# State-space, cross-attention and butterfly feed-forward layer over four time steps

A Trainium2 kernel in Tile, and a series of changes to it. Each change is traced through the code, then its result is given.

The kernel first builds four state-space taps in `gt`, block-diagonal keys in `kbd`, values in `vsb`, and the dense up and down matrices `wup` and `wdn` from butterfly factors, with temporary tiles in the `prep` pool. The generator `_prepare` is stepped together with `front(0, ...)`; afterwards each `feed_forward` of 128 tokens is stepped together with the `front` of the next 128, if there is one. `front` normalizes, applies the taps, runs attention over 77 keys in 16 heads and normalizes again, passing PSUM tiles through the two slots of tag `f`; `feed_forward` uses tag `h` and the accumulators `y0` to `y3`. Matmuls and transposes run on the tensor engine, evictions on the vector and scalar engines, and some products and sums on GpSimd. No line waits by hand: the build derives every wait from the tiles that instructions read and write, and a tile's slot passes on only when all users of the earlier tile are done.

## The inputs

The reference program's inputs, by name, type and shape:

~~~text
x: float32 [4, 2048, 512]
ctx_1024: float32 [4, 77, 512]
L0_attn_log_dt: float32 [64]
L0_attn_log_Lambda_real: float32 [64]
L0_attn_Lambda_imag: float32 [64]
L0_attn_V: complex64 [64, 64]
L0_attn_Vinv: complex64 [64, 64]
L0_xattn_Wq: float32 [512, 512]
L0_xattn_Wk: float32 [512, 512]
L0_xattn_Wv: float32 [512, 512]
L0_xattn_Wo: float32 [512, 512]
L0_ffn_W_exp: float32 [512, 2048]
L0_ffn_b_exp: float32 [2048]
L0_ffn_up_weights: float32 [11, 1024, 2, 2]
L0_ffn_up_bias: float32 [2048]
L0_ffn_down_weights: float32 [11, 1024, 2, 2]
L0_ffn_W_con: float32 [2048, 512]
L0_ffn_b_con: float32 [512]
L0_ffn_down_bias: float32 [512]
~~~

## The kernel

This version passes the check below.

~~~python
import math
from contextlib import ExitStack
import numpy as np
import concourse.bass as bass
import concourse.tile as tile
from concourse import mybir
from concourse.masks import make_identity
from concourse._compat import with_exitstack
F32 = mybir.dt.float32
I32 = mybir.dt.int32
AF = mybir.ActivationFunctionType
ALU = mybir.AluOpType
AX = mybir.AxisListType
P = 128
T, B, D = 4, 2048, 512
NS = 64
NK, NH, DH = 77, 16, 32
HID = 2048
NC = D // P
NB = HID // P
NU = B // P
HC = D + 1
LOW = 7
HIGH = 4
LN_EPS = 1e-5
MAGIC = 12582912.0
def _f32(v):
    return float(np.float32(v))
def _split(v, bits, n):
    out = []
    for _ in range(n - 1):
        m, e = math.frexp(v)
        s = math.ldexp(math.trunc(m * 2.0 ** bits), e - bits)
        out.append(s)
        v -= s
    return out + [_f32(v)]
def _exp(nc, pool, out, x, n):
    k = pool.tile([NS, n], F32, tag=f"exp_k{n}", name="exp_k")
    r = pool.tile([NS, n], F32, tag=f"exp_r{n}", name="exp_r")
    p = pool.tile([NS, n], F32, tag=f"exp_p{n}", name="exp_p")
    ki = pool.tile([NS, n], I32, tag=f"exp_i{n}", name="exp_i")
    nc.vector.tensor_scalar(k, x, 1.0 / math.log(2.0), MAGIC, ALU.mult, ALU.add)
    nc.vector.tensor_scalar(k, k, -MAGIC, None, ALU.add)
    nc.vector.tensor_scalar(k, k, -126.0, 127.0, ALU.max, ALU.min)
    hi, lo = _split(math.log(2.0), 12, 2)
    nc.vector.scalar_tensor_tensor(r, k, -hi, x, ALU.mult, ALU.add)
    nc.vector.scalar_tensor_tensor(r, k, -lo, r, ALU.mult, ALU.add)
    nc.vector.tensor_scalar(p, r, 1.0 / math.factorial(8), None, ALU.mult)
    for i in range(7, 0, -1):
        nc.vector.scalar_tensor_tensor(p, p, 1.0 / math.factorial(i), r, ALU.add, ALU.mult)
    nc.vector.tensor_scalar(k, k, 127.0, 8388608.0, ALU.add, ALU.mult)
    nc.vector.tensor_copy(ki, k)
    nc.vector.scalar_tensor_tensor(out, p, 1.0, ki.bitcast(F32), ALU.add, ALU.mult)
def _recurrence_taps(nc, pool, psum, ssm_vec, ssm_vt, ssm_vinv, gt):
    vec = pool.tile([NS, 3], F32, name="vec")
    vt = pool.tile([NS, 3, NS], F32, name="vt")
    pz = pool.tile([NS, 2, 2 * NS], F32, tag="pz", bufs=2, name="pz")
    nc.sync.dma_start(out=vec, in_=ssm_vec)
    nc.sync.dma_start(out=vt[:, 0:2, :], in_=ssm_vt)
    nc.sync.dma_start(out=pz, in_=ssm_vinv)
    e = pool.tile([NS, 2], F32, name="e")
    _exp(nc, pool, e, vec[:, 0:2], 2)
    dt = e[:, 0:1]
    th = pool.tile([NS, 2], F32, name="th")
    nc.vector.tensor_tensor(th[:, 0:1], e[:, 1:2], dt, ALU.mult)
    nc.vector.tensor_scalar(th[:, 0:1], th[:, 0:1], -1.0, None, ALU.mult)
    nc.vector.tensor_tensor(th[:, 1:2], vec[:, 2:3], dt, ALU.mult)
    mag = pool.tile([NS, 1], F32, name="mag")
    _exp(nc, pool, mag, th[:, 0:1], 1)
    k = pool.tile([NS, 1], F32, name="k")
    r = pool.tile([NS, 2], F32, name="r")
    nc.vector.tensor_scalar(k, th[:, 1:2], 0.5 / math.pi, MAGIC, ALU.mult, ALU.add)
    nc.vector.tensor_scalar(k, k, -MAGIC, None, ALU.add)
    prev = th[:, 1:2]
    for c in _split(2.0 * math.pi, 8, 5):
        nc.vector.scalar_tensor_tensor(r[:, 0:1], k, -c, prev, ALU.mult, ALU.add)
        prev = r[:, 0:1]
    nc.vector.tensor_scalar(r[:, 0:1], r[:, 0:1], -3.1415925, 3.1415925, ALU.max, ALU.min)
    nc.vector.tensor_scalar(r[:, 1:2], r[:, 0:1], 0.5, None, ALU.mult)
    sn = pool.tile([NS, 2], F32, name="sn")
    nc.scalar.activation(sn, r, AF.Sin)
    az = pool.tile([NS, 2], F32, name="az")
    nc.vector.tensor_tensor(az[:, 0:1], sn[:, 1:2], sn[:, 1:2], ALU.mult)
    nc.vector.tensor_scalar(az[:, 0:1], az[:, 0:1], -2.0, 1.0, ALU.mult, ALU.add)
    nc.vector.tensor_tensor(az[:, 0:1], az[:, 0:1], mag, ALU.mult)
    nc.vector.tensor_tensor(az[:, 1:2], sn[:, 0:1], mag, ALU.mult)
    nc.vector.tensor_scalar(vt[:, 2, :], vt[:, 1, :], -1.0, None, ALU.mult)
    nc.vector.tensor_scalar(pz, pz, dt, None, ALU.mult)
    nc.gpsimd.memset(gt, 0.0)
    for j in range(T):
        ps = psum.tile([P, 512], F32, tag="f", name="ps_g")
        nc.tensor.matmul(ps[:, 0:NS], lhsT=pz[:, 0, :], rhs=vt[:, 0, :], start=True, stop=False)
        nc.tensor.matmul(ps[:, 0:NS], lhsT=pz[:, 1, :], rhs=vt[:, 2, :], start=False, stop=True)
        for h in range(2):
            if j + h < T:
                q = slice(h * NS, (h + 1) * NS)
                nc.vector.tensor_scalar(gt[q, j + h, :], ps[q, 0:NS], 2.0, None, ALU.mult)
        if j == T - 1:
            break
        rr = psum.tile([P, 512], F32, tag="f", name="ps_rr")[0:NS, 0 : 2 * NS]
        ri = psum.tile([P, 512], F32, tag="f", name="ps_ri")[0:NS, 0 : 2 * NS]
        nc.tensor.matmul(rr, lhsT=vt[:, 0, :], rhs=pz[:, 0, :], start=True, stop=False)
        nc.tensor.matmul(rr, lhsT=vt[:, 2, :], rhs=pz[:, 1, :], start=False, stop=True)
        nc.tensor.matmul(ri, lhsT=vt[:, 0, :], rhs=pz[:, 1, :], start=True, stop=False)
        nc.tensor.matmul(ri, lhsT=vt[:, 1, :], rhs=pz[:, 0, :], start=False, stop=True)
        nxt = pool.tile([NS, 2, 2 * NS], F32, tag="pz", bufs=2, name="pz_next")
        ti = pool.tile([NS, 2, 2 * NS], F32, tag="ti", name="ti")
        nc.vector.tensor_scalar(ti[:, 0, :], ri, az[:, 1:2], None, ALU.mult)
        nc.vector.scalar_tensor_tensor(nxt[:, 0, :], rr, az[:, 0:1], ti[:, 0, :], ALU.mult, ALU.subtract)
        nc.vector.tensor_scalar(ti[:, 1, :], rr, az[:, 1:2], None, ALU.mult)
        nc.vector.scalar_tensor_tensor(nxt[:, 1, :], ri, az[:, 0:1], ti[:, 1, :], ALU.mult, ALU.add)
        pz = nxt
def _keys_values(nc, psum, ctx_t, wk_t, wv_t, kbd, vsb, room):
    wk = room[:, 0, :].rearrange("p (c e) -> p c e", c=NC)
    wv = room[:, 1, :].rearrange("p (c e) -> p c e", c=NC)
    ct = room[:, 2, 0 : NC * T * NK].rearrange("p (c k) -> p c k", c=NC)
    nc.sync.dma_start(out=ct, in_=ctx_t.rearrange("(c p) k -> p c k", p=P))
    nc.sync.dma_start(out=wk, in_=wk_t.rearrange("(c p) e -> p c e", p=P))
    nc.sync.dma_start(out=wv, in_=wv_t.rearrange("(c p) e -> p c e", p=P))
    nc.gpsimd.memset(kbd, 0.0)
    for g in range(NC):
        ps = psum.tile([P, 512], F32, tag="h", name="ps_k")
        for c in range(NC):
            nc.tensor.matmul(ps[:, 0 : T * NK], lhsT=wk[:, c, g * P : (g + 1) * P], rhs=ct[:, c, :],
                             start=c == 0, stop=c == NC - 1)
        for j in range(4):
            q = slice(j * DH, (j + 1) * DH)
            nc.vector.tensor_copy(kbd[q, :, g, j * NK : (j + 1) * NK],
                                  ps[q, 0 : T * NK].rearrange("p (b k) -> p b k", b=T))
    for b in range(T):
        ps = psum.tile([P, 512], F32, tag="h", name="ps_v")
        for c in range(NC):
            nc.tensor.matmul(ps[0:NK, :], lhsT=ct[:, c, b * NK : (b + 1) * NK], rhs=wv[:, c, :],
                             start=c == 0, stop=c == NC - 1)
        nc.scalar.copy(vsb[:, b, :], ps[0:NK, :])
def _low_products(nc, low, transposed):
    e, off = low[:, 0 : 2 * NB], 2 * NB
    for s in range(1, LOW):
        n = 2 ** s
        w = low[:, off : off + NB * 2 * n]
        off += NB * 2 * n
        if transposed:
            v, old = w.rearrange("p (x c) -> p x c", c=2), e.unsqueeze(2).to_broadcast([P, NB * n, 2])
        else:
            v = w.rearrange("p (b r x) -> p b r x", b=NB, r=2)
            old = e.rearrange("p (b x) -> p b x", b=NB).unsqueeze(2).to_broadcast([P, NB, 2, n])
        nc.gpsimd.tensor_tensor(v, v, old, ALU.mult)
        e = w
    return e.rearrange("p (b x) -> p b x", b=NB)
def _high_products(nc, pool, high, by_end):
    e = None
    for q in range(HIGH):
        n = 2 ** q
        h = NB // (2 * n)
        new = pool.tile([P, NB, 2 * n], F32, tag=f"hp{q}", name=f"hp{q}")
        if by_end and q == HIGH - 1:
            v = new.rearrange("p (t l) (h f g) -> p h f g t l", h=h, f=2, t=2)
        else:
            v = new.rearrange("p (h f g) (t l) -> p h f g t l", h=h, f=2, t=2)
        for f in range(2):
            for to in range(2):
                c = high[:, q, :, 2 * to + f].rearrange("p (h l) -> p h l", h=h)
                if q == 0:
                    nc.gpsimd.tensor_copy(v[:, :, f, 0, to, :], c)
                    continue
                old = e.rearrange("p (h f g) l -> p h f g l", h=h, f=2)
                for i in range(h):
                    nc.gpsimd.tensor_tensor(v[:, i, f, :, to, :], old[:, i, f],
                                            c[:, i, :].unsqueeze(1).to_broadcast([P, n, n]), ALU.mult)
        e = new
    return e
def _regrouped(nc, pool, scratch, e, name):
    nc.sync.dma_start(out=scratch.rearrange("(b j) k -> j b k", j=P), in_=e)
    out = pool.tile([P, NB, NB], F32, tag="hp", bufs=2, name=name)
    nc.sync.dma_start(out=out, in_=scratch.rearrange("(p m) k -> p m k", m=NB))
    return out
def _prepare(nc, pool, banks, dram, ident, wexp_t, up_low, up_high, up_bias, dn_low, dn_high, wcon, wup, wdn, bias):
    sub = P // NB
    rows = dram.tile([HID, D], F32, name="rows_up")
    rows_dn = dram.tile([HID, D], F32, name="rows_dn")
    brow = dram.tile([2, HID], F32, name="brow")
    hscr = [dram.tile([HID, NB], F32, name=f"hscr{i}") for i in range(2)]
    t = wdn
    mask = pool.tile([P, sub], F32, name="mask")
    nc.vector.tensor_reduce(mask, ident.rearrange("p (b i) -> p i b", i=sub), AX.X, ALU.add)
    def evict(i, out, ps):
        if i % 2:
            nc.scalar.copy(out, ps)
        else:
            nc.vector.tensor_copy(out, ps)
    def diagonal(hp, m):
        bd = pool.tile([P, NB, sub], F32, tag="bd", bufs=3, name="bd")
        nc.gpsimd.tensor_tensor(bd, hp[:, m, :].unsqueeze(2).to_broadcast([P, NB, sub]),
                                mask.unsqueeze(1).to_broadcast([P, NB, sub]), ALU.mult)
        return bd.rearrange("p b i -> p (b i)")
    low = pool.tile([P, NB * 2 * (P - 1)], F32, tag="lowc", name="low_up")
    high = pool.tile([P, HIGH, NB // 2, 4], F32, tag="highc", bufs=2, name="high_up")
    ub = pool.tile([P, NB], F32, name="ub")
    b1 = pool.tile([P, NB], F32, name="b1")
    b2 = pool.tile([P, NB], F32, name="b2")
    nc.sync.dma_start(out=low, in_=up_low)
    nc.sync.dma_start(out=high, in_=up_high)
    nc.sync.dma_start(out=ub, in_=up_bias)
    src = wexp_t.rearrange("(b p) d -> p b d", p=P)
    nc.sync.dma_start(out=b1, in_=src[:, :, D])
    for i in range(4):
        nc.sync.dma_start(out=t[:, 4 * i : 4 * i + 4, :], in_=src[:, 4 * i : 4 * i + 4, 0:D])
    yield
    e = _low_products(nc, low, False)
    hp = _regrouped(nc, pool, hscr[0], _high_products(nc, pool, high, False), "hp_up")
    yield
    pb = banks()
    for b in range(NB):
        ps = banks()
        nc.tensor.matmul(ps, lhsT=e[:, b, :], rhs=t[:, b, :], start=True, stop=True)
        nc.tensor.matmul(pb[:, b : b + 1], lhsT=e[:, b, :], rhs=b1[:, b : b + 1], start=True, stop=True)
        evict(b, t[:, b, :], ps)
        nc.sync.dma_start(out=rows[b * P : (b + 1) * P, :], in_=t[:, b, :])
        if b % 4 == 3:
            yield
    nc.vector.tensor_copy(b1, pb[:, 0:NB])
    nc.sync.dma_start(out=brow[0, :].rearrange("(b p) -> p b", p=P), in_=b1)
    nc.sync.dma_start(out=b2, in_=brow[0, :].rearrange("(p m) -> p m", m=NB))
    back = rows.rearrange("(p m) d -> p m d", m=NB)
    for i in range(4):
        nc.sync.dma_start(out=t[:, 4 * i : 4 * i + 4, :], in_=back[:, 4 * i : 4 * i + 4, :])
    high = pool.tile([P, HIGH, NB // 2, 4], F32, tag="highc", bufs=2, name="high_dn")
    nc.sync.dma_start(out=high, in_=dn_high)
    yield
    hp_dn = _regrouped(nc, pool, hscr[1], _high_products(nc, pool, high, True), "hp_dn")
    low = pool.tile([P, NB * 2 * (P - 1)], F32, tag="lowc", name="low_dn")
    nc.sync.dma_start(out=low, in_=dn_low)
    e = _low_products(nc, low, True)
    yield
    pb = banks()
    for m in range(NB):
        bd = diagonal(hp, m)
        ps = banks().rearrange("p (c k) -> p c k", c=NC)
        for c in range(NC):
            nc.tensor.matmul(ps[:, c, :], lhsT=t[:, m, c * P : (c + 1) * P], rhs=bd, start=True, stop=True)
        nc.tensor.matmul(pb[:, m : m + 1], lhsT=bd, rhs=b2[:, m : m + 1], start=True, stop=True)
        evict(m, wup.rearrange("p c (k m) -> p m c k", m=NB)[:, m], ps)
        if m % 4 == 3:
            yield
    nc.vector.tensor_copy(b2, pb[:, 0:NB])
    nc.sync.dma_start(out=brow[1, :].rearrange("(p m) -> p m", m=NB), in_=b2)
    nc.sync.dma_start(out=b1, in_=brow[1, :].rearrange("(b p) -> p b", p=P))
    nc.vector.tensor_tensor(bias, b1, ub, ALU.add)
    src = wcon.rearrange("(p m) d -> p m d", m=NB)
    for i in range(4):
        nc.sync.dma_start(out=t[:, 4 * i : 4 * i + 4, :], in_=src[:, 4 * i : 4 * i + 4, :])
    yield
    for m in range(NB):
        ps = banks()
        nc.tensor.matmul(ps, lhsT=diagonal(hp_dn, m), rhs=t[:, m, :], start=True, stop=True)
        evict(m, t[:, m, :], ps)
        nc.sync.dma_start(out=rows_dn.rearrange("(p m) d -> p m d", m=NB)[:, m, :], in_=t[:, m, :])
        if m % 4 == 3:
            yield
    src = rows_dn.rearrange("(b p) d -> p b d", p=P)
    for i in range(4):
        nc.sync.dma_start(out=t[:, 4 * i : 4 * i + 4, :], in_=src[:, 4 * i : 4 * i + 4, :])
    yield
    for b in range(NB):
        ps = banks()
        nc.tensor.matmul(ps, lhsT=e[:, b, :], rhs=t[:, b, :], start=True, stop=True)
        evict(b, wdn[:, b, :], ps)
        if b % 4 == 3:
            yield
@with_exitstack
def kernel_body(ctx: ExitStack, tc: tile.TileContext, x, ctx_t, ssm_vec, ssm_vt, ssm_vinv, wq_t, wk_t, wv_t,
                        wo_t, wexp_t, up_low, up_high, up_bias, dn_low, dn_high, wcon, b_con, down_bias, out):
    nc = tc.nc
    const = ctx.enter_context(tc.tile_pool(name="const", bufs=1))
    xpool = ctx.enter_context(tc.tile_pool(name="x", bufs=2))
    work = ctx.enter_context(tc.tile_pool(name="work", bufs=2))
    small = ctx.enter_context(tc.tile_pool(name="small", bufs=2))
    dram = ctx.enter_context(tc.tile_pool(name="dram", bufs=1, space=bass.MemoryType.DRAM))
    psum = ctx.enter_context(tc.tile_pool(name="psum", bufs=2, space=bass.MemoryType.PSUM))
    psum_y = ctx.enter_context(tc.tile_pool(name="psum_y", bufs=1, space=bass.MemoryType.PSUM))
    ident = const.tile([P, P], F32, name="ident")
    gt = const.tile([P, T, NS], F32, name="gt")
    kbd = const.tile([P, T, NC, 4 * NK], F32, name="kbd")
    vsb = const.tile([NK, T, D], F32, name="vsb")
    wq = const.tile([P, NC, D], F32, name="wq")
    wo = const.tile([P, NC, D], F32, name="wo")
    wup = const.tile([P, NC, HID], F32, name="wup")
    wdn = const.tile([P, NB, D], F32, name="wdn")
    hbias = const.tile([P, NB], F32, name="hbias")
    ybias = const.tile([P, D], F32, name="ybias")
    make_identity(nc, ident)
    def load_x(u):
        xt = xpool.tile([P, T, D], F32, tag="xt", name=f"xt{u}")
        nc.sync.dma_start(out=xt, in_=x[:, u * P : (u + 1) * P, :].rearrange("t p d -> p t d"))
        return xt
    def norm_stats(xt):
        st = small.tile([P, T, 6], F32, tag="st", name="st")
        mv = small.tile([P, T, 2], F32, tag="mv", name="mv")
        for t in range(T):
            nc.vector.bn_stats(st[:, t, :], xt[:, t, :])
            nc.vector.bn_aggr(mv[:, t, :], st[:, t, :])
        v = small.tile([P, T], F32, tag="v", name="v")
        vi = small.tile([P, T], I32, tag="vi", name="vi")
        y = small.tile([P, T], F32, tag="y", name="y")
        w = small.tile([P, T], F32, tag="w", name="w")
        nc.vector.tensor_scalar(v, mv[:, :, 1], LN_EPS, None, ALU.add)
        nc.vector.tensor_scalar(vi, v.bitcast(I32), 1, None, ALU.logical_shift_right)
        nc.vector.tensor_scalar(y.bitcast(I32), vi, -1.0, 1597463007.0, ALU.mult, ALU.add)
        nc.vector.tensor_scalar(v, v, -0.5, None, ALU.mult)
        for _ in range(3):
            nc.vector.tensor_tensor(w, y, v, ALU.mult)
            nc.vector.tensor_tensor(w, w, y, ALU.mult)
            nc.vector.scalar_tensor_tensor(y, w, 1.5, y, ALU.add, ALU.mult)
        return mv, y
    def norm_step(xt, mv, y, t, xnt):
        xn = work.tile([P, D], F32, tag="xn", name="xn")
        nc.vector.tensor_scalar(xn, xt[:, t, :], mv[:, t, 0:1], y[:, t : t + 1], ALU.subtract, ALU.mult)
        ps = psum.tile([P, NC, P], F32, tag="f", name="ps_t")
        for c in range(NC):
            nc.tensor.transpose(ps[:, c, :], xn[:, c * P : (c + 1) * P], ident)
        nc.scalar.copy(xnt[:, :, t, :], ps)
    def normed(xt, res):
        mv, y = norm_stats(xt)
        xnt = work.tile([P, NC, T, P], F32, tag="xnt", bufs=2, name="xnt")
        for t in range(T):
            norm_step(xt, mv, y, t, xnt)
            yield
        res.append(xnt)
    def normed_pairs(xt, res):
        mv, y = norm_stats(xt)
        xpt = work.tile([P, T // 2, D // NS, P], F32, tag="xnt", bufs=2, name="xpt")
        for i in range(T // 2):
            xn = work.tile([P, D // NS, 2, NS], F32, tag="xp", bufs=1, name="xp")
            for k in range(2):
                t = 2 * i + k
                nc.vector.tensor_scalar(xn[:, :, k, :], xt[:, t, :].rearrange("p (f n) -> p f n", n=NS),
                                        mv[:, t, 0:1], y[:, t : t + 1], ALU.subtract, ALU.mult)
            for h in range(2):
                ps = psum.tile([P, NC, P], F32, tag="f", name="ps_t")
                for f in range(NC):
                    nc.tensor.transpose(ps[:, f, :], xn[:, NC * h + f, :, :].rearrange("p k n -> p (k n)"), ident)
                nc.scalar.copy(xpt[:, i, NC * h : NC * h + NC, :], ps)
            yield
            yield
        res.append(xpt)
    def front(u, xt, res):
        got = []
        yield from normed_pairs(xt, got)
        xpt = got.pop()
        for c in range(NC):
            ps = psum.tile([P, T, P], F32, tag="f", name="ps_s")
            for f in range(P // NS):
                for i in range(T // 2):
                    nc.tensor.matmul(ps[:, 2 * i : T, f * NS : (f + 1) * NS], lhsT=xpt[:, i, c * (P // NS) + f, :],
                                     rhs=gt[:, 0 : T - 2 * i, :], start=i == 0, stop=i == T // 2 - 1)
            xc = xt[:, :, c * P : (c + 1) * P]
            nc.vector.tensor_tensor(xc, ps, xc, ALU.add)
            yield
        yield from normed(xt, got)
        xnt = got.pop()
        qt = work.tile([P, NC, T, P], F32, tag="qt", bufs=1, name="qt")
        for g in range(NC):
            ps = psum.tile([P, T, P], F32, tag="f", name="ps_q")
            for c in range(NC):
                nc.tensor.matmul(ps, lhsT=wq[:, c, g * P : (g + 1) * P], rhs=xnt[:, c, :, :],
                                 start=c == 0, stop=c == NC - 1)
            nc.scalar.copy(qt[:, g, :, :], ps)
            yield
        probs = [None] * T
        for t in range(T + 1):
            if t < T:
                pr = work.tile([P, NH, NK], F32, tag="pr", name="pr")
                for g in range(NC):
                    ps = psum.tile([P, 512], F32, tag="f", name="ps_sc")
                    nc.tensor.matmul(ps[:, 0 : 4 * NK], lhsT=qt[:, g, t, :], rhs=kbd[:, t, g, :], start=True, stop=True)
                    sc = ps[:, 0 : 4 * NK].rearrange("p (j k) -> p j k", j=4)
                    mx = small.tile([P, 4], F32, tag="mx", bufs=4, name="mx")
                    pg = pr[:, 4 * g : 4 * g + 4, :]
                    nc.vector.tensor_reduce(mx, sc, AX.X, ALU.max)
                    nc.vector.tensor_tensor(pg, sc, mx.unsqueeze(2).to_broadcast([P, 4, NK]), ALU.subtract)
                    nc.scalar.activation(pg, pg, AF.Exp, scale=1.0 / math.sqrt(DH))
                sm = small.tile([P, NH], F32, tag="sm", name="sm")
                nc.vector.tensor_reduce(sm, pr, AX.X, ALU.add)
                nc.vector.reciprocal(sm, sm)
                nc.gpsimd.tensor_tensor(pr, pr, sm.unsqueeze(2).to_broadcast([P, NH, NK]), ALU.mult)
                probs[t] = pr
                yield
            if t == 0:
                continue
            pr, tt = probs[t - 1], t - 1
            po = psum.tile([P, NC, P], F32, tag="f", name="ps_o")
            for g in range(NC):
                pt_ps = psum.tile([P, 4, P], F32, tag="f", name="ps_pt")
                for j in range(4):
                    nc.tensor.transpose(pt_ps[0:NK, j, :], pr[:, 4 * g + j, :], ident)
                pt = work.tile([NK, 4, P], F32, tag="pt", bufs=3, name="pt")
                if g % 2:
                    nc.scalar.copy(pt, pt_ps[0:NK])
                else:
                    nc.vector.tensor_copy(pt, pt_ps[0:NK])
                for j in range(4):
                    h = 4 * g + j
                    nc.tensor.matmul(po[j * DH : (j + 1) * DH, g, :], lhsT=vsb[:, tt, h * DH : (h + 1) * DH],
                                     rhs=pt[:, j, :], start=True, stop=True, tile_position=(0, j * DH))
            ot = work.tile([P, NC, P], F32, tag="ot", name="ot")
            nc.vector.tensor_copy(ot, po)
            yield
            ps = psum.tile([P, D], F32, tag="f", name="ps_w")
            for g in range(NC):
                nc.tensor.matmul(ps, lhsT=ot[:, g, :], rhs=wo[:, g, :], start=g == 0, stop=g == NC - 1)
            nc.vector.tensor_tensor(xt[:, tt, :], ps, xt[:, tt, :], ALU.add)
            yield
        yield from normed(xt, got)
        nc.gpsimd.tensor_tensor(xt, xt, ybias.unsqueeze(1).to_broadcast([P, T, D]), ALU.add)
        res.append((u, xt, got.pop()))
    def feed_forward(u, xt, xnt, other):
        acc = [psum_y.tile([P, D], F32, tag=f"y{t}", name=f"ps_y{t}") for t in range(T)]
        def down(b, ht):
            for t in range(T):
                nc.tensor.matmul(acc[t], lhsT=ht[:, t, :], rhs=wdn[:, b, :], start=b == 0, stop=b == NB - 1)
        ht = None
        for b in range(NB):
            ps = psum.tile([P, T, P], F32, tag="h", name="ps_h")
            for c in range(NC):
                nc.tensor.matmul(ps, lhsT=wup[:, c, b * P : (b + 1) * P], rhs=xnt[:, c, :, :],
                                 start=c == 0, stop=c == NC - 1)
            if ht is not None:
                down(b - 1, ht)
            ht = ffn.tile([P, T, P], F32, tag="ht", bufs=3, name="ht")
            nc.scalar.activation(ht, ps, AF.Gelu, bias=hbias[:, b : b + 1])
            for _ in range(2):
                next(other, None)
        down(NB - 1, ht)
        for t in range(T):
            yo = ffn.tile([P, D], F32, tag="yo", name="yo")
            nc.vector.tensor_tensor(yo, acc[t], xt[:, t, :], ALU.add)
            nc.sync.dma_start(out=out[t, u * P : (u + 1) * P, :], in_=yo)
        for _ in other:
            pass
    turn = [0]
    def banks():
        turn[0] = (turn[0] + 1) % (T + 2)
        if turn[0] < T:
            return psum_y.tile([P, D], F32, tag=f"y{turn[0]}", name="ps_p")
        return psum.tile([P, D], F32, tag="h", name="ps_p")
    xts = {0: load_x(0)}
    ready = []
    with tc.tile_pool(name="prep", bufs=1) as pool:
        _recurrence_taps(nc, pool, psum, ssm_vec, ssm_vt, ssm_vinv, gt)
        prep = _prepare(nc, pool, banks, dram, ident, wexp_t, up_low, up_high, up_bias, dn_low, dn_high, wcon,
                        wup, wdn, hbias)
        next(prep)
        _keys_values(nc, psum, ctx_t, wk_t, wv_t, kbd, vsb, wup)
        nc.sync.dma_start(out=wq, in_=wq_t.rearrange("(c p) e -> p c e", p=P))
        nc.sync.dma_start(out=wo, in_=wo_t.rearrange("(c p) e -> p c e", p=P))
        db = wup[:, 3, 0:D]
        nc.sync.dma_start(out=ybias, in_=b_con.partition_broadcast(P))
        nc.sync.dma_start(out=db, in_=down_bias.partition_broadcast(P))
        nc.gpsimd.tensor_tensor(ybias, ybias, db, ALU.add)
        xts[1] = load_x(1)
        first = front(0, xts.pop(0), ready)
        for _ in prep:
            next(first, None)
        for _ in first:
            pass
    ffn = ctx.enter_context(tc.tile_pool(name="ffn", bufs=2))
    for u in range(NU):
        other = front(u + 1, xts.pop(u + 1), ready) if u + 1 < NU else iter(())
        feed_forward(*ready.pop(0), other)
        if u + 2 < NU:
            xts[u + 2] = load_x(u + 2)
def _low_coefs(w, transposed):
    part = np.arange(P)
    out = []
    order = range(LOW - 1, -1, -1) if transposed else range(LOW)
    for s in order:
        n = 2 ** s
        ws = w[s].reshape(NB, P // (2 * n), n, 2, 2)
        bit = (part >> s) & 1
        if transposed:
            got = ws[:, :, part & (n - 1)]
            got = got[:, :, part, bit]
            got = got.transpose(2, 0, 1, 3)
        else:
            got = ws[:, part >> (s + 1)]
            got = got.transpose(1, 4, 0, 3, 2)[part, bit]
        out.append(got.reshape(P, -1))
    return np.ascontiguousarray(np.concatenate(out, axis=1))
def _high_coefs(w):
    return np.ascontiguousarray(w[LOW:].reshape(HIGH, NB // 2, P, 4).transpose(2, 0, 1, 3))
def _layout(i):
    i = {k: np.asarray(v) for k, v in i.items()}
    v = np.ascontiguousarray(i["L0_attn_V"]).view(np.float32).reshape(NS, NS, 2)
    vinv = np.ascontiguousarray(i["L0_attn_Vinv"]).view(np.float32).reshape(NS, NS, 2).transpose(0, 2, 1)
    up, dn = i["L0_ffn_up_weights"], i["L0_ffn_down_weights"]
    arrays = {
        "x": i["x"],
        "ctx_t": i["ctx_1024"].transpose(2, 0, 1).reshape(D, T * NK),
        "ssm_vec": np.stack([i["L0_attn_log_dt"], i["L0_attn_log_Lambda_real"], i["L0_attn_Lambda_imag"]], axis=1),
        "ssm_vt": v.transpose(1, 2, 0),
        "ssm_vinv": np.concatenate([vinv, vinv], axis=2),
        "wq_t": i["L0_xattn_Wq"].T,
        "wk_t": i["L0_xattn_Wk"].T,
        "wv_t": i["L0_xattn_Wv"].T,
        "wo_t": i["L0_xattn_Wo"].T,
        "wexp_t": np.concatenate([i["L0_ffn_W_exp"].T, i["L0_ffn_b_exp"][:, None]], axis=1),
        "up_low": _low_coefs(up, False),
        "up_high": _high_coefs(up),
        "up_bias": i["L0_ffn_up_bias"].reshape(NB, P).T,
        "dn_low": _low_coefs(dn, True),
        "dn_high": _high_coefs(dn),
        "wcon": i["L0_ffn_W_con"],
        "b_con": i["L0_ffn_b_con"],
        "down_bias": i["L0_ffn_down_bias"],
    }
    return {k: np.ascontiguousarray(a) for k, a in arrays.items()}
def kernel(**inputs):
    import concourse.bacc as _bacc
    from concourse.bass_utils import run_bass_kernel_spmd as _run
    nc = _bacc.Bacc("TRN2", target_bir_lowering=False, num_devices=1)
    arrays, args = {}, []
    for name, a in _layout(inputs).items():
        arrays[f"in_{name}"] = a
        args.append(nc.dram_tensor(f"in_{name}", a.shape, mybir.dt.from_np(a.dtype), kind="ExternalInput").ap())
    args.append(nc.dram_tensor("out_0", (T, B, D), F32, kind="ExternalOutput").ap())
    with tile.TileContext(nc) as tc:
        kernel_body(tc, *args)
    r = _run(nc, [arrays], core_ids=[0])
    return r.results[0]["out_0"]
~~~

## The check

Each version is built for the chip and then run in the instruction-level simulator with its race detector on. The run must end, and the outputs must be finite and agree with the reference within bounds. A version can fail by a data race (a PSUM bank conflict among them), a semaphore race, a deadlock, NaN or inf, wrong values, a read of memory that it has not written, or a refusal by the build. The simulator fills memory that was never written with NaN and refuses most reads of bytes that still belong to an earlier tile. Tile gives a tile its slot at its first write; tiles of one tag take their slots in the order in which the code first writes them, while other ready work may be reordered; a deadlock over slots is found when the kernel is built.

## Change 1, to the kernel above

~~~diff
--- before.py
+++ after.py
@@ -189,7 +189,7 @@
         else:
             nc.vector.tensor_copy(out, ps)
     def diagonal(hp, m):
-        bd = pool.tile([P, NB, sub], F32, tag="bd", bufs=3, name="bd")
+        bd = pool.tile([P, NB, sub], F32, tag="bd", bufs=2, name="bd")
         nc.gpsimd.tensor_tensor(bd, hp[:, m, :].unsqueeze(2).to_broadcast([P, NB, sub]),
                                 mask.unsqueeze(1).to_broadcast([P, NB, sub]), ALU.mult)
         return bd.rearrange("p b i -> p (b i)")
@@ -393,7 +393,7 @@
                 pt_ps = psum.tile([P, 4, P], F32, tag="f", name="ps_pt")
                 for j in range(4):
                     nc.tensor.transpose(pt_ps[0:NK, j, :], pr[:, 4 * g + j, :], ident)
-                pt = work.tile([NK, 4, P], F32, tag="pt", bufs=3, name="pt")
+                pt = work.tile([NK, 4, P], F32, tag="pt", name="pt")
                 if g % 2:
                     nc.scalar.copy(pt, pt_ps[0:NK])
                 else:
~~~

The change cuts the buffers of `bd` in `diagonal` from three to two, and drops `bufs=3` from `pt`, which then takes the two of the `work` pool. Two things are to be checked: whether each `bd` slot is rewritten only after all matmuls reading its earlier tile have finished, and whether each `pt` slot is refilled only after the `po` matmuls of group `g - 2` have read it.

`banks()` deals tags in a ring of six: `y1`, `y2`, `y3`, `h`, `h`, `y0`. The first `pb` is call 1 and its loop takes calls 2 to 17, so the second `pb` is call 18 and holds `y0`, which has one buffer. In the `diagonal(hp, m)` loop, `ps` is call 19 + m, so `m = 5` and `m = 11` also draw `y0`. `pb` leaves `y0` only after `nc.vector.tensor_copy(b2, pb[:, 0:NB])`, which needs a column matmul from all sixteen `bd` tiles.

The `ps` matmuls of `m = 5` wait for `y0`, so its `bd` keeps one slot. The other serves 6 to 10, then `m = 11` takes it and keeps it, queued for `y0` behind 5. The `bd` of `m = 12` has no slot, column 12 of `pb` is never written, the copy into `b2` never runs, and `y0` is never freed. The circle is closed.

For `pt`, the `po` matmuls of group `g - 2` need nothing from group `g`, so two slots turn over. The deadlock lies in `bd`.

Verdict: it deadlocks.

Result: the version deadlocked.

~~~text
DeadlockException: Deadlock detected!
Tile xt2_2104 (needed by I-2105, InstDMACopy from kernel.py::294) is waiting for a slot of tag 'xt' of pool 'x' (bufs=2); all of that tag's slots are held by xt0_89, xt1_311.
Tile ps_p_625 (needed by I-626, InstMatmult from kernel.py::240) is waiting for a slot of tag 'y0' of pool 'psum_y' (bufs=1); all of that tag's slots are held by ps_p_571.
Tile bd_730 (needed by I-731, InstTensorTensor from kernel.py::193) is waiting for a slot of tag 'bd' (without tag= or offset=, a tile's tag is its name) of pool 'prep' (bufs=2); all of that tag's slots are held by bd_623, bd_713.
If the tiles on a line above must be live at the same time, raise bufs= for their tag or give some of them another tag.
  line 526, in kernel: with tile.TileContext(nc) as tc:
~~~

## Change 2, to the kernel above

~~~diff
--- before.py
+++ after.py
@@ -119,7 +119,7 @@
     nc.sync.dma_start(out=wv, in_=wv_t.rearrange("(c p) e -> p c e", p=P))
     nc.gpsimd.memset(kbd, 0.0)
     for g in range(NC):
-        ps = psum.tile([P, 512], F32, tag="h", name="ps_k")
+        ps = psum.tile([P, 512], F32, tag="a", name="ps_k")
         for c in range(NC):
             nc.tensor.matmul(ps[:, 0 : T * NK], lhsT=wk[:, c, g * P : (g + 1) * P], rhs=ct[:, c, :],
                              start=c == 0, stop=c == NC - 1)
~~~

The change gives the `ps_k` tiles in `_keys_values` a tag of their own, `a`, in the `psum` pool in place of the shared tag `h`. Two things are to be checked: whether the slots of tags `f`, `h` and `a` in `psum` and of `y0` to `y3` in `psum_y` together fit the PSUM banks, and whether each `ps_k` slot is reused only after its copies into `kbd`.

Pool `psum` is opened with `bufs=2`, and each of its tiles holds 512 fp32 per partition, 2 KiB, which is one bank. Tag `f` serves the taps and `front`: two banks. Tag `h` is still used by `ps_v`, `ps_h` and the `ps_p` tiles of `banks()`: two banks. The new tag `a` names no `bufs`, so it takes two more. `psum` stays open for the whole of `kernel_body`, so these six banks are reserved throughout, although `ps_k` lives only inside `_keys_values`.

Pool `psum_y` has `bufs=1` and four tags, `y0` to `y3`, of one bank each: four banks, 8 KiB. The Trainium skill's page "PSUM — Partial Sum Buffer" gives eight banks of 2 KiB per partition. Six from eight leaves two, and `psum_y` needs four.

On reuse, the four `ps_k` tiles would alternate over two slots, with `g = 2` waiting for the four copies of `g = 0` into `kbd`. That order is sound, but the build stops at placing `psum_y`.

Verdict: the build refuses it.

Result: the version was refused by the build.

~~~text
ValueError: Not enough space for pool "psum_y" with 8 kb per partition, max_allocated=0 in MemoryType.PSUM. There was 2 banks left
  Pool allocated at kernel.py:280
  line 527, in kernel: kernel_body(tc, *args)
~~~

## Change 3, to the kernel above

~~~diff
--- before.py
+++ after.py
@@ -393,7 +393,7 @@
                 pt_ps = psum.tile([P, 4, P], F32, tag="f", name="ps_pt")
                 for j in range(4):
                     nc.tensor.transpose(pt_ps[0:NK, j, :], pr[:, 4 * g + j, :], ident)
-                pt = work.tile([NK, 4, P], F32, tag="pt", bufs=3, name="pt")
+                pt = work.tile([NK, 4, P], F32, tag="pt", name="pt")
                 if g % 2:
                     nc.scalar.copy(pt, pt_ps[0:NK])
                 else:
~~~

The change removes `bufs=3` from the `pt` tile in `front`, so that `pt` takes the two buffers of the `work` pool. Two things are to be checked: whether the copy into `pt` for group `g` waits for the four matmuls that read group `g - 2`, and whether `pt_ps` and `po` can still take and free the two slots of tag `f` without a cycle of waits.

Each `pt` has one writer, a scalar or vector copy from `pt_ps[0:NK]`, and four readers, the matmuls into `po` with `rhs=pt[:, j, :]`. With two slots, group 2 takes the slot of group 0 and group 3 that of group 1; the next `tt` continues the rotation. A slot passes on only when all four matmuls on the earlier tile are done, so the copy of group `g` waits for group `g - 2`.

In tag `f` the order of first writes for one `tt` is `pt_ps` of group 0, `po`, `pt_ps` of groups 1 to 3, then `ps_w`. `po` is first written by a matmul of group 0 and keeps one slot until `nc.vector.tensor_copy(ot, po)`; the other slot carries the later `pt_ps` tiles one after another. A `pt_ps` held back by a full `pt` waits on matmuls of group `g - 2`, whose inputs `pt` and `vsb` are already written and whose `po` already has its slot. They need no further slot, so every wait points to earlier work and no cycle forms.

Verdict: it passes the check.

Result: the version passed the check.

## Change 4, to the kernel above

~~~diff
--- before.py
+++ after.py
@@ -92,9 +92,8 @@
         nc.tensor.matmul(ps[:, 0:NS], lhsT=pz[:, 0, :], rhs=vt[:, 0, :], start=True, stop=False)
         nc.tensor.matmul(ps[:, 0:NS], lhsT=pz[:, 1, :], rhs=vt[:, 2, :], start=False, stop=True)
         for h in range(2):
-            if j + h < T:
-                q = slice(h * NS, (h + 1) * NS)
-                nc.vector.tensor_scalar(gt[q, j + h, :], ps[q, 0:NS], 2.0, None, ALU.mult)
+            q = slice(h * NS, (h + 1) * NS)
+            nc.vector.tensor_scalar(gt[q, j, q], ps[q, 0:NS], 2.0, None, ALU.mult)
         if j == T - 1:
             break
         rr = psum.tile([P, 512], F32, tag="f", name="ps_rr")[0:NS, 0 : 2 * NS]
@@ -279,7 +278,7 @@
     psum = ctx.enter_context(tc.tile_pool(name="psum", bufs=2, space=bass.MemoryType.PSUM))
     psum_y = ctx.enter_context(tc.tile_pool(name="psum_y", bufs=1, space=bass.MemoryType.PSUM))
     ident = const.tile([P, P], F32, name="ident")
-    gt = const.tile([P, T, NS], F32, name="gt")
+    gt = const.tile([P, T, P], F32, name="gt")
     kbd = const.tile([P, T, NC, 4 * NK], F32, name="kbd")
     vsb = const.tile([NK, T, D], F32, name="vsb")
     wq = const.tile([P, NC, D], F32, name="wq")
@@ -326,33 +325,15 @@
             norm_step(xt, mv, y, t, xnt)
             yield
         res.append(xnt)
-    def normed_pairs(xt, res):
-        mv, y = norm_stats(xt)
-        xpt = work.tile([P, T // 2, D // NS, P], F32, tag="xnt", bufs=2, name="xpt")
-        for i in range(T // 2):
-            xn = work.tile([P, D // NS, 2, NS], F32, tag="xp", bufs=1, name="xp")
-            for k in range(2):
-                t = 2 * i + k
-                nc.vector.tensor_scalar(xn[:, :, k, :], xt[:, t, :].rearrange("p (f n) -> p f n", n=NS),
-                                        mv[:, t, 0:1], y[:, t : t + 1], ALU.subtract, ALU.mult)
-            for h in range(2):
-                ps = psum.tile([P, NC, P], F32, tag="f", name="ps_t")
-                for f in range(NC):
-                    nc.tensor.transpose(ps[:, f, :], xn[:, NC * h + f, :, :].rearrange("p k n -> p (k n)"), ident)
-                nc.scalar.copy(xpt[:, i, NC * h : NC * h + NC, :], ps)
-            yield
-            yield
-        res.append(xpt)
     def front(u, xt, res):
         got = []
-        yield from normed_pairs(xt, got)
-        xpt = got.pop()
+        yield from normed(xt, got)
+        xnt = got.pop()
         for c in range(NC):
             ps = psum.tile([P, T, P], F32, tag="f", name="ps_s")
-            for f in range(P // NS):
-                for i in range(T // 2):
-                    nc.tensor.matmul(ps[:, 2 * i : T, f * NS : (f + 1) * NS], lhsT=xpt[:, i, c * (P // NS) + f, :],
-                                     rhs=gt[:, 0 : T - 2 * i, :], start=i == 0, stop=i == T // 2 - 1)
+            for s in range(T):
+                nc.tensor.matmul(ps[:, s:T, :], lhsT=xnt[:, c, s, :], rhs=gt[:, 0 : T - s, :],
+                                 start=s == 0, stop=s == T - 1)
             xc = xt[:, :, c * P : (c + 1) * P]
             nc.vector.tensor_tensor(xc, ps, xc, ALU.add)
             yield
~~~

The change widens `gt` to a 128-column block per tap, removes `normed_pairs`, and has `front` apply the taps to `xnt` one time step at a time. Two things are to be checked: whether `gt` holds each tap in both diagonal blocks and zeros elsewhere, and whether the four matmuls into `ps_s` sum tap `t - s` for every `s` up to `t`, with one `start` covering the bank.

`ssm_vinv` carries `vinv` twice side by side, so `pz` has 128 columns, and rows 0 to 63 and 64 to 127 of `ps_g` both hold tap `j`. `nc.gpsimd.memset(gt, 0.0)` precedes the loop. With `q` as 0:64 and then 64:128, `gt[q, j, q]` receives the two diagonal blocks for each of the four `j`, and nothing writes the off-diagonal blocks. Each tap is therefore a block-diagonal 128 by 128 matrix for the two 64-feature groups of a chunk.

For chunk `c`, `xnt[:, c, s, :]` holds 128 features by 128 tokens of step `s`. The rhs `gt[:, 0 : T - s, :]` lands on `ps[:, s:T, :]`, so output step `t` receives tap `t - s` from every `s` from 0 to `t`. The matmul of `s = 0` writes all 4 x 128 columns, one bank on 128 partitions, with `start`. The Trainium skill's page "PSUM — Partial Sum Buffer" states that such a matmul sets the bits it writes, and later ones without the flag add there. The three others write subsets, so every column sums correctly before the add into `xc`.

Verdict: it passes the check.

Result: the version passed the check.

## Change 5, on top of change 3

~~~diff
--- before.py
+++ after.py
@@ -393,7 +393,7 @@
                 pt_ps = psum.tile([P, 4, P], F32, tag="f", name="ps_pt")
                 for j in range(4):
                     nc.tensor.transpose(pt_ps[0:NK, j, :], pr[:, 4 * g + j, :], ident)
-                pt = work.tile([NK, 4, P], F32, tag="pt", name="pt")
+                pt = work.tile([NK, 4, P], F32, tag="pt", bufs=2, name="pt")
                 if g % 2:
                     nc.scalar.copy(pt, pt_ps[0:NK])
                 else:
@@ -402,7 +402,7 @@
                     h = 4 * g + j
                     nc.tensor.matmul(po[j * DH : (j + 1) * DH, g, :], lhsT=vsb[:, tt, h * DH : (h + 1) * DH],
                                      rhs=pt[:, j, :], start=True, stop=True, tile_position=(0, j * DH))
-            ot = work.tile([P, NC, P], F32, tag="ot", name="ot")
+            ot = work.tile([P, NC, P], F32, tag="ot", bufs=1, name="ot")
             nc.vector.tensor_copy(ot, po)
             yield
             ps = psum.tile([P, D], F32, tag="f", name="ps_w")
~~~

The change writes `bufs=2` on the `pt` tile explicitly and gives the `ot` tile one buffer in place of two. Two things are to be checked: whether the copy of `po` into `ot` can always wait for the preceding `ps_w` matmuls without a cycle through the slots of tag `f`, and whether `bufs=2` on `pt` agrees with the default of `work`.

One `ot` slot means that `nc.vector.tensor_copy(ot, po)` for `tt + 1` waits for the four matmuls `lhsT=ot[:, g, :]` into `ps_w` of `tt`. Those need `wo`, loaded once, and a slot of tag `f`. In code order the first writes of tag `f` run: `po` and the last `pt_ps` of `tt`, `ps_w` of `tt`, then any `ps_sc` and the `pt_ps` and `po` tiles of `tt + 1`.

So `ps_w` of `tt` gets its slot before `po` of `tt + 1` exists in PSUM. The slots in front of it are freed by the copies of `po` into `ot` and of `pt_ps` into `pt`, both of the same `tt`. While `po` of `tt + 1` holds a slot, the one new wait of its copy is for `ps_w` matmuls that already own theirs, and the other slot still carries its `pt_ps` tiles in turn, so no cycle closes.

`work` is opened with `bufs=2`, and tag `pt` has this one call. In the version it starts from, `pt` takes that default, so writing `bufs=2` gives the same two slots of 2 KiB. `ot` shrinks from 4 KiB to 2 KiB, so SBUF use only falls.

Verdict: it passes the check.

Result: the version passed the check.

## Change 6, on top of change 4

~~~diff
--- before.py
+++ after.py
@@ -434,7 +434,7 @@
         _keys_values(nc, psum, ctx_t, wk_t, wv_t, kbd, vsb, wup)
         nc.sync.dma_start(out=wq, in_=wq_t.rearrange("(c p) e -> p c e", p=P))
         nc.sync.dma_start(out=wo, in_=wo_t.rearrange("(c p) e -> p c e", p=P))
-        db = wup[:, 3, 0:D]
+        db = pool.tile([P, D], F32, name="db")
         nc.sync.dma_start(out=ybias, in_=b_con.partition_broadcast(P))
         nc.sync.dma_start(out=db, in_=down_bias.partition_broadcast(P))
         nc.gpsimd.tensor_tensor(ybias, ybias, db, ALU.add)
~~~

The change places `db` in a tile of its own in the `prep` pool, where it was a slice of `wup`. Two things are to be checked: whether `prep` with the added `db` fits SBUF beside `const`, `x`, `work` and `small`, and whether the add into `ybias` reads `db` after its DMA has landed and before the space of `prep` passes to `ffn`.

Per partition, `const` holds `kbd` 19.25 KiB, `wup` and `wdn` 64, `wq`, `wo` and `vsb` 24, `gt` and `ybias` 4, and `ident` and `hbias` under 0.6: 111.8 KiB. `x` takes 16; `work` takes 47.6 (`xnt` 16, `pr` 9.6, `qt` 8, `pt` 6, `xn` and `ot` 8); `small` takes 0.75. `prep` is 26.7, of which `lowc` is 15.9, and `db` adds 2 KiB: 28.7. The sum is 204.9 KiB. The Trainium skill's page "SBUF — State Buffer" gives about 208 KiB usable, so about 3 KiB stay free.

`db` is written by one DMA and read by one instruction, `nc.gpsimd.tensor_tensor(ybias, ybias, db, ALU.add)`, which reads the tiles of both broadcast DMAs and so waits for both completions. The add is traced inside the `prep` block. `ffn`, 10 KiB of `ht` and `yo`, opens after that block, and a tile placed on old `prep` space waits until its earlier owner's users are done. For `db` the last user is this add, so its bytes are never overwritten early.

Verdict: it passes the check.

Result: the version passed the check.
